# Three-slot ring for the rounded adjacency tiles, a four-unit buffer for the transposed user features, and a new matmul order in the last group

A Trainium2 kernel in raw Bass, reviewed for correctness before it was run.

## The reference

~~~python
import numpy as np
import jax
import jax.numpy as jnp
def _softmax(x, axis=-1):
    return jax.nn.softmax(x, axis=axis)
def _gelu(x):
    return jax.nn.gelu(x, approximate=True)
def _silu(x):
    return jax.nn.silu(x)
def _sigmoid(x):
    return jax.nn.sigmoid(x)
def _layernorm(x, axis=-1, eps=1e-05):
    m = jnp.mean(x, axis=axis, keepdims=True)
    v = jnp.var(x, axis=axis, keepdims=True)
    return (x - m) / jnp.sqrt(v + eps)
def _scatter_add(tgt, idx, src, axis=0):
    return tgt.at[idx].add(src)
def _segment_sum(src, seg, n):
    return jax.ops.segment_sum(src, seg, n)
kernel_name = 'mk_adj_preln_d1_adj_r2_bb32ed'
def setup_inputs(seed: int=0):
    np.random.seed(seed)
    _w = jnp.asarray
    def _rec_inputs():
        import jax
        import jax.numpy as jnp
        _gk = jax.random.key(seed)
        x = -8.776e-05 + 1 * jax.random.normal(jax.random.fold_in(_gk, 1), (10000, 128), jnp.float32)
        _a = jax.random.bernoulli(jax.random.fold_in(_gk, 2), 0.0016, (10000, 10000))
        _a = jnp.logical_or(_a, jnp.eye(10000, dtype=bool))
        _af = _a.astype(jnp.float32)
        _af = _af * jax.random.uniform(jax.random.fold_in(_gk, 3), (10000, 10000), jnp.float32, 0.05, 1)
        adj = _af
        return (x, adj)
    x, adj = _rec_inputs()
    def _L0_gnn_setup():
        import jax, jax.numpy as jnp
        import numpy as np
        N_USER = 10000
        N_ITEM = 10000
        HID = 128
        key = jax.random.key(seed)
        k1, k2, k3, k4, k5, k6, k7 = jax.random.split(key, 7)
        scale = 1.0 / np.sqrt(HID)
        return {'user_feat': jax.random.normal(k1, (N_USER, HID), dtype=jnp.float32), 'item_feat': jax.random.normal(k2, (N_ITEM, HID), dtype=jnp.float32), 'adj': jax.random.uniform(k3, (N_USER, N_ITEM), dtype=jnp.float32), 'W_item': jax.random.uniform(k4, (HID, HID), dtype=jnp.float32, minval=-scale, maxval=scale), 'b_item': jax.random.uniform(k5, (HID,), dtype=jnp.float32, minval=-scale, maxval=scale), 'W_user': jax.random.uniform(k6, (HID, HID), dtype=jnp.float32, minval=-scale, maxval=scale), 'b_user': jax.random.uniform(k7, (HID,), dtype=jnp.float32, minval=-scale, maxval=scale)}
    _L0_gnn_all = _L0_gnn_setup()
    _L0_gnn_in = {k: v for k, v in _L0_gnn_all.items() if k in ('item_feat', 'W_item', 'b_item', 'W_user', 'b_user')}
    del _L0_gnn_all
    return {'x': x, 'adj': adj, 'L0_gnn_item_feat': _L0_gnn_in['item_feat'], 'L0_gnn_W_item': _L0_gnn_in['W_item'], 'L0_gnn_b_item': _L0_gnn_in['b_item'], 'L0_gnn_W_user': _L0_gnn_in['W_user'], 'L0_gnn_b_user': _L0_gnn_in['b_user']}
def reference(x, adj, L0_gnn_item_feat, L0_gnn_W_item, L0_gnn_b_item, L0_gnn_W_user, L0_gnn_b_user):
    import jax
    import jax.numpy as jnp
    def _L0_gnn_ref(user_feat, item_feat, adj, W_item, b_item, W_user, b_user):
        import jax, jax.numpy as jnp
        import numpy as np
        N_USER = 10000
        N_ITEM = 10000
        HID = 128
        h = item_feat @ W_item.T + b_item
        b = user_feat @ W_user.T + b_user
        return jax.nn.relu(adj @ h + b)
    h = jnp.maximum(_layernorm(x, axis=-1), 0.0)
    x = x + _L0_gnn_ref(h, L0_gnn_item_feat, adj, L0_gnn_W_item, L0_gnn_b_item, L0_gnn_W_user, L0_gnn_b_user)
    return x
_drawn_inputs = setup_inputs
def setup_inputs(seed=0):
    import zlib
    import numpy as np
    out = dict(_drawn_inputs(seed))
    spreads = {}
    factors = {}
    for name, (base, spread) in spreads.items():
        noise = np.random.default_rng([zlib.crc32(name.encode()), seed]).standard_normal(out[name].shape)
        drawn = base * np.exp(spread * noise) if base else spread * noise
        out[name] = jnp.asarray(drawn.astype(out[name].dtype))
    for name, factor in factors.items():
        out[name] = (out[name] * factor).astype(out[name].dtype)
    return out
~~~

## The kernel before

This version passed the check below.

~~~python
from contextlib import ExitStack
import concourse.bass as bass
from concourse import mybir
P = 128
N_USER = 10000
N_ITEM = 10000
HID = 128
EPS = 1e-5
ACC_BANKS = 4
BANK_PITCH = 512
SLOT_W = ACC_BANKS * BANK_PITCH
BANK_W = 512
GROUP_W = ACC_BANKS * BANK_W
GROUPS = -(-N_USER // GROUP_W)
LAST_BANK_W = N_USER - (GROUPS * ACC_BANKS - 1) * BANK_W
BLOCK = 32
SLICES = HID // BLOCK
UNIT_BLOCKS = BANK_W // BLOCK
GROUP_BLOCKS = GROUP_W // BLOCK
WARM_BLOCKS = P // BLOCK
RING_GAP = 96
CHUNKS = N_ITEM // P
REM = N_ITEM - CHUNKS * P
A_SLOTS = 8
S_SLOTS = 4
PAIR = 2
ROWS_BLOCK = 64
REM_ROWS = 3 * REM + 2
REM_HI = 2 * REM
DMA_SCRATCH = 8192
REM_AFTER = 30
TRIO = 3
TRIOS = CHUNKS // TRIO
TRIO_W = TRIO * P
H_BANKS = 2
LEAD = 2
ITEM_SLOTS = 2
PIECE_TRIOS = 2
PIECES = TRIOS // PIECE_TRIOS
PIECE_W = PIECE_TRIOS * TRIO_W
PIECE_TILES = PIECE_TRIOS * TRIO
UNITS = ACC_BANKS
BODY = 12
H_REM_AT = 28
BU_AT = 24
WU_AT = 38
FREE = 1
QUARTERED = 2
HALVED = 10
ROWS_AT = 14
SMALL_AFTER = 18
PARTS = ACC_BANKS - 1
GATHERS = 2 * SLICES - 1
WARM_FIRST = 7
WARM_THEN = 4
LAST_TILES = 3
assert 0 < LAST_BANK_W <= BANK_W <= BANK_PITCH and BANK_W % BLOCK == 0 and SLICES * BLOCK == P
assert CHUNKS % TRIO == 0 and PIECES * PIECE_TRIOS == TRIOS
assert REM_ROWS <= ROWS_BLOCK and PAIR * ROWS_BLOCK <= P and ACC_BANKS % PAIR == 0
F32 = mybir.dt.float32
F32R = mybir.dt.float32r
ALU = mybir.AluOpType
ACT = mybir.ActivationFunctionType
AX_X = mybir.AxisListType.X
SUM_EVERY = 2
REM_EVERY = 4
FIRST = {"sum": 22, "mean": 33, "centre": 34, "square": 37, "sum_squares": 38, "wide_every": 4, "eps": 55, "sqrt": 57, "root": 58,
         "norm": (59, 63, 67, 72), "turned": (61, 65, 70, 74), "turned_lo": (62, 66, 71, 75), "user": (66, 77),
         "rem_round": 48, "rem_subtract": 50, "rem": 56}
LATER = {"sum": 6, "mean": 18, "centre": 19, "square": 22, "sum_squares": 23, "wide_every": 5, "eps": 44, "sqrt": 46, "root": 47,
         "norm": (52, 57, 62, 68), "turned": (55, 60, 66, 71), "turned_lo": (56, 61, 67, 72), "user": (62, 74),
         "rem_round": 32, "rem_subtract": 35, "rem": 46}
X_AT = 14
AHEAD = 2
def unit_at(c, at, every):
    k, rest = divmod(c - at, every)
    return k if rest == 0 and 0 <= k < UNITS else None
def unit_in(c, tiles):
    return tiles.index(c) if c in tiles else None
def at_of(g, step):
    return (FIRST if g == 0 else LATER)[step]
def bank_w(g, k):
    return LAST_BANK_W if g == GROUPS - 1 and k == ACC_BANKS - 1 else BANK_W
def blocks(g, k):
    return slice(k * UNIT_BLOCKS, k * UNIT_BLOCKS + -(-bank_w(g, k) // BLOCK))
def parts_of(g, c):
    if g > 0 or c >= QUARTERED + HALVED:
        return 1
    return ACC_BANKS if c < QUARTERED else ACC_BANKS // 2
def parts_before(c):
    return sum(parts_of(0, i) - 1 for i in range(c))
def group_w(g):
    return sum(bank_w(g, k) for k in range(ACC_BANKS))
def graph_layer(nc, adj_tiles, adj_rem, item_t, x_slices, x_t, w_item_and_bias, w_user_t, b_user, out_t):
    with ExitStack() as ctx:
        def sb(name, shape, dt=F32):
            return ctx.enter_context(nc.sbuf_tensor(name, shape, dt))
        def sem(name):
            return ctx.enter_context(nc.semaphore(name))
        wi_bi = sb("wi_bi", [P, 2, HID])
        wi, bi = wi_bi[:, 0, :], wi_bi[:, 1, :]
        wu_at = nc.sbuf_base
        wu = sb("wu", [P, HID])
        wu_lo = nc.alloc_sbuf_tensor_at("wu_lo", [P, HID], F32R, offset=wu_at)
        wu_hi = sb("wu_hi", [P, HID], F32R)
        sb("gap", [P, RING_GAP])
        hi_ring = sb("hi_ring", [P, S_SLOTS, SLOT_W], F32R)
        h_hi = sb("h_hi", [P, CHUNKS, HID], F32R)
        h_lo = sb("h_lo", [P, CHUNKS, HID], F32R)
        ring_at = nc.sbuf_base
        a_ring = sb("a_ring", [P, A_SLOTS, SLOT_W])
        lo_ring = nc.alloc_sbuf_tensor_at("lo_ring", [P, A_SLOTS, SLOT_W], F32R, offset=ring_at)
        rem_at = nc.sbuf_base
        a_rem = sb("a_rem", [P, PAIR, BANK_W])
        rem_parts = sb("rem_parts", [P, PAIR, BANK_W], F32R)
        turned_hi = nc.alloc_sbuf_tensor_at("turned_hi", [P, PAIR, BANK_W], F32R, offset=rem_at)
        turned_lo = nc.alloc_sbuf_tensor_at("turned_lo", [P, PAIR, BANK_W], F32R, offset=rem_at + PAIR * BANK_W * 4)
        h_rem = sb("h_rem", [P, HID], F32R)
        bu = sb("bu", [1, HID])
        bu_hi = sb("bu_hi", [1, HID], F32R)
        bu_lo = sb("bu_lo", [1, HID], F32R)
        items = sb("items", [P, ITEM_SLOTS, PIECE_W])
        items_rem = sb("items_rem", [P, REM])
        h_full = sb("h_full", [P, H_BANKS, TRIO, HID])
        h_full_rem_at = nc.sbuf_base
        h_full_rem = sb("h_full_rem", [REM, HID])
        h_rem_lo = nc.alloc_sbuf_tensor_at("h_rem_lo", [REM, HID], F32R, offset=h_full_rem_at)
        y_at = nc.sbuf_base
        y = sb("y", [P, ACC_BANKS, BANK_W])
        gathered = nc.alloc_sbuf_tensor_at("gathered", [P, SLICES, GROUP_BLOCKS], F32, offset=y_at + PARTS * BANK_W * 4)
        rows = sb("rows", [P, GROUP_BLOCKS, BLOCK])
        normed_t = sb("normed_t", [P, UNIT_BLOCKS, BLOCK])
        squares = normed_t
        stat = sb("stat", [P, 5, GROUP_BLOCKS])
        sums, var, std, inv, root = (stat[:, i, :] for i in range(5))
        banks = [[ctx.enter_context(nc.psum_tensor(f"acc{half}{k}", [P, 512], F32)) for k in range(ACC_BANKS)] for half in range(2)]
        h_banks, h_rem_bank, warm_bank = banks[1][2:4], banks[1][1], banks[1][0]
        def acc_of(g):
            return banks[g % 2]
        def columns_of(blocks_tile):
            return blocks_tile[:, :, :].rearrange("p b i -> p (b i)")
        w_item_loaded = sem("w_item_loaded")
        user_loaded = sem("user_loaded")
        item_loaded = [sem(f"item_loaded{i}") for i in range(ITEM_SLOTS)]
        item_first_loaded = sem("item_first_loaded")
        item_rem_loaded = sem("item_rem_loaded")
        a_loaded = [sem(f"a_loaded{s}") for s in range(A_SLOTS)]
        part_hi = sem("part_hi")
        part_lo = sem("part_lo")
        rem_loaded = sem("rem_loaded")
        rem_moved = sem("rem_moved")
        rem_hi_set = sem("rem_hi_set")
        rem_lo_set = sem("rem_lo_set")
        h_rem_lo_set = sem("h_rem_lo_set")
        bu_hi_set = sem("bu_hi_set")
        bu_lo_set = sem("bu_lo_set")
        wu_hi_set = sem("wu_hi_set")
        wu_lo_set = sem("wu_lo_set")
        turned_hi_set = sem("turned_hi_set")
        turned_lo_set = sem("turned_lo_set")
        rows_loaded = [sem(f"rows_loaded{k}") for k in range(UNITS)]
        warm_set = sem("warm_set")
        sums_gathered = sem("sums_gathered")
        squares_gathered = sem("squares_gathered")
        h_first_done = sem("h_first_done")
        h_first_summed = sem("h_first_summed")
        h_first_hi_set = sem("h_first_hi_set")
        h_first_lo_set = sem("h_first_lo_set")
        h_done = sem("h_done")
        h_summed = sem("h_summed")
        h_hi_set = sem("h_hi_set")
        h_lo_set = sem("h_lo_set")
        h_rem_done = sem("h_rem_done")
        h_rem_summed = sem("h_rem_summed")
        rem_set = sem("rem_set")
        hi_written = sem("hi_written")
        lo_written = sem("lo_written")
        hi_used = [sem(f"hi_used{s}") for s in range(S_SLOTS)]
        chunk_used = [sem(f"chunk_used{s}") for s in range(S_SLOTS)]
        acc_done = sem("acc_done")
        y_ready = [sem(f"y_ready{k}") for k in range(ACC_BANKS)]
        stored = sem("stored")
        last_stored = sem("last_stored")
        rem_used = sem("rem_used")
        chain = sem("chain")
        summed = sem("summed")
        mean_ready = sem("mean_ready")
        centred_ready = sem("centred_ready")
        squares_ready = sem("squares_ready")
        squares_summed = sem("squares_summed")
        var_summed = sem("var_summed")
        var_ready = sem("var_ready")
        std_ready = sem("std_ready")
        root_ready = sem("root_ready")
        normed_ready = sem("normed_ready")
        normed_t_ready = sem("normed_t_ready")
        user_done = sem("user_done")
        x_loaded = sem("x_loaded")
        block = ctx.enter_context(nc.Block())
        @block.sync
        def _(sp):
            def load_piece(piece):
                slot = piece % ITEM_SLOTS
                if piece >= ITEM_SLOTS:
                    sp.wait_ge(h_done, PIECE_TRIOS * (piece - ITEM_SLOTS + 1))
                sp.dma_start(items[:, slot, :], item_t[:, piece * PIECE_W:(piece + 1) * PIECE_W]).then_inc(item_loaded[slot], 16)
            def load_tile(g, c):
                n = g * CHUNKS + c
                s, old = n % A_SLOTS, n - A_SLOTS
                if old >= 0:
                    sp.wait_ge(chunk_used[old % S_SLOTS], old // S_SLOTS + 1)
                sp.dma_start(a_ring[:, s, 0:group_w(g)], adj_tiles[n, :, 0:group_w(g)]).then_inc(a_loaded[s], 16)
            def load_rem(g):
                if g > 0:
                    sp.wait_ge(user_done, UNITS * g)
                for k in range(ACC_BANKS):
                    row, n = k % PAIR * ROWS_BLOCK, BANK_W
                    sp.dma_start(a_rem[row:row + REM_ROWS, k // PAIR, 0:n], adj_rem[g * ACC_BANKS + k, :, 0:n]).then_inc(rem_loaded, 16)
            def load_small():
                sp.dma_start(items_rem[:, :], item_t[:, CHUNKS * P:N_ITEM]).then_inc(item_rem_loaded, 16)
                sp.dma_start(wu[:, :], w_user_t).then_inc(user_loaded, 16)
                sp.dma_start(bu[:, :], b_user).then_inc(user_loaded, 16)
            def store(k):
                sp.wait_ge(y_ready[k], GROUPS)
                sp.dma_start(out_t[GROUPS - 1, :, k, 0:BANK_W], y[:, k, 0:BANK_W]).then_inc(last_stored, 16)
            sp.dma_start(items[:, 0, 0:TRIO_W], item_t[:, 0:TRIO_W]).then_inc(item_first_loaded, 16)
            load_tile(0, 0)
            sp.dma_start(items[:, 0, TRIO_W:PIECE_W], item_t[:, TRIO_W:PIECE_W]).then_inc(item_loaded[0], 16)
            load_tile(0, 1)
            load_tile(0, 2)
            load_piece(1)
            for c in range(3, A_SLOTS):
                if c == PIECE_TILES:
                    load_piece(2)
                load_tile(0, c)
            for g in range(GROUPS):
                for c in range(CHUNKS):
                    if g == 0 and c == SMALL_AFTER:
                        load_small()
                    if c == REM_AFTER:
                        load_rem(g)
                    if g == 0 and c % PIECE_TILES == 0 and 2 <= c // PIECE_TILES < PIECES - 1:
                        load_piece(c // PIECE_TILES + 1)
                    if g > 0 or c >= A_SLOTS:
                        load_tile(g, c)
            for k in range(PARTS):
                store(k)
            sp.wait_ge(last_stored, 16 * ACC_BANKS)
        @block.gpsimd
        def _(pool):
            nc.gpsimd.memset(normed_t[:, 0:WARM_BLOCKS, :], 1.0).then_inc(warm_set, 1)
            def load_rows(g, k):
                pool.dma_start(rows[:, blocks(g, k), :], x_slices[g, :, blocks(g, k), :]).then_inc(rows_loaded[k], 16)
            def load_x(g, k):
                pool.dma_start(y[:, k, 0:bank_w(g, k)], x_t[g, :, k, 0:bank_w(g, k)]).then_inc(x_loaded, 16)
            def gather(arrived):
                pool.dma_start(gathered[:, 0, :], sums[:, :]).then_inc(arrived, 16)
                for turn in range(1, SLICES):
                    at = turn * BLOCK
                    pool.dma_start(gathered[0:P - at, turn, :], sums[at:P, :]).then_inc(arrived, 16)
                    pool.dma_start(gathered[P - at:P, turn, :], sums[0:at, :]).then_inc(arrived, 16)
            def gather_sums(g):
                pool.wait_ge(summed, UNITS * (g + 1))
                gather(sums_gathered)
            def gather_squares(g):
                pool.wait_ge(mean_ready, g + 1)
                pool.wait_ge(squares_summed, UNITS * (g + 1))
                gather(squares_gathered)
            def move_rem_weights():
                pool.wait_ge(h_rem_lo_set, 1)
                pool.wait_ge(bu_hi_set, 1)
                pool.wait_ge(bu_lo_set, 1)
                for part in range(PAIR):
                    row = part * ROWS_BLOCK
                    pool.dma_start(h_rem[row + REM:row + 2 * REM, :], h_rem_lo[:, :]).then_inc(rem_moved, 16)
                    pool.dma_start(h_rem[row + 3 * REM:row + 3 * REM + 1, :], bu_hi[:, :]).then_inc(rem_moved, 16)
                    pool.dma_start(h_rem[row + 3 * REM + 1:row + 3 * REM + 2, :], bu_lo[:, :]).then_inc(rem_moved, 16)
            for g in range(GROUPS):
                if g > 0:
                    for k in range(ACC_BANKS):
                        pool.wait_ge(y_ready[k], g)
                        pool.dma_start(out_t[g - 1, :, k, :], y[:, k, :]).then_inc(stored, 16)
                    pool.wait_ge(stored, g * (16 * ACC_BANKS))
                if g == 0:
                    for k in range(UNITS):
                        pool.wait_ge(hi_written, ROWS_AT + SUM_EVERY * k)
                        load_rows(0, k)
                for k in range(UNITS):
                    if k == (1 if g == 0 else 0):
                        gather_sums(g)
                    if k == PARTS:
                        gather_squares(g)
                        pool.wait_ge(var_summed, g + 1)
                    pool.wait_ge(hi_written, g * CHUNKS + X_AT + k * BODY)
                    load_x(g, k)
                    if (g, k) == (0, 1):
                        move_rem_weights()
                if g + 1 < GROUPS:
                    for k in range(UNITS):
                        pool.wait_ge(normed_t_ready, g * UNITS + k + 1)
                        load_rows(g + 1, k)
        @block.scalar
        def _(act):
            act.dma_start(wi_bi[:, :, :], w_item_and_bias).then_inc(w_item_loaded, 16)
            def tile_there(g, c):
                n = g * CHUNKS + c
                act.wait_ge(a_loaded[n % A_SLOTS], (n // A_SLOTS + 1) * 16)
            def slot_free(g, c):
                n = g * CHUNKS + c
                if n >= S_SLOTS:
                    act.wait_ge(lo_written, n - S_SLOTS + 1)
                    act.wait_ge(hi_used[n % S_SLOTS], n // S_SLOTS)
            def round_hi(g, c):
                n, cols = g * CHUNKS + c, slice(0, group_w(g))
                tile_there(g, c)
                slot_free(g, c)
                nc.scalar.copy(hi_ring[:, n % S_SLOTS, cols], a_ring[:, n % A_SLOTS, cols]).then_inc(hi_written, 1)
            def round_part(c, part, parts):
                s, r, w = c % A_SLOTS, c % S_SLOTS, GROUP_W // parts
                if part == 0:
                    tile_there(0, c)
                    slot_free(0, c)
                cols = slice(part * w, (part + 1) * w)
                nc.scalar.copy(hi_ring[:, r, cols], a_ring[:, s, cols]).then_inc(part_hi if part < parts - 1 else hi_written, 1)
            def h_first_round_hi():
                act.wait_ge(h_first_summed, 1)
                nc.scalar.copy(h_hi[:, 0, :], h_full[:, 0, 0, :]).then_inc(h_first_hi_set, 1)
            def h_round_hi(trio):
                if trio == 0:
                    act.wait_ge(h_summed, 1)
                    nc.scalar.copy(h_hi[:, 1:TRIO, :], h_full[:, 0, 1:TRIO, :]).then_inc(h_hi_set, 1)
                    return
                act.wait_ge(h_summed, trio + 1)
                nc.scalar.copy(h_hi[:, trio * TRIO:(trio + 1) * TRIO, :], h_full[:, trio % H_BANKS, :, :]).then_inc(h_hi_set, 1)
            def h_rem_round():
                act.wait_ge(h_rem_summed, 1)
                for part in range(PAIR):
                    for at in (0, REM_HI):
                        row = part * ROWS_BLOCK + at
                        nc.scalar.copy(h_rem[row:row + REM, :], h_full_rem[:, :]).then_inc(rem_set, 1)
            def bu_round():
                act.wait_ge(user_loaded, 2 * 16)
                nc.scalar.copy(bu_hi[:, :], bu[:, :]).then_inc(bu_hi_set, 1)
            def wu_round():
                nc.scalar.copy(wu_hi[:, :], wu[:, :]).then_inc(wu_hi_set, 1)
            def left_over_round(g, part):
                if part == 0:
                    act.wait_ge(rem_loaded, (g + 1) * (16 * ACC_BANKS))
                    if g > 0:
                        act.wait_ge(rem_used, g)
                rows_p = slice(part * ROWS_BLOCK, part * ROWS_BLOCK + REM_ROWS)
                nc.scalar.copy(rem_parts[rows_p, :, :], a_rem[rows_p, :, :]).then_inc(rem_hi_set, 1)
            def turned_round(g, k):
                u, n = g * UNITS + k, bank_w(g, k)
                act.wait_ge(normed_t_ready, u + 1)
                if k < PAIR:
                    act.wait_ge(rem_used, g + 1)
                else:
                    act.wait_ge(user_done, u - PAIR + 1)
                nc.scalar.copy(turned_hi[:, k % PAIR, 0:n], columns_of(normed_t)[:, 0:n]).then_inc(turned_hi_set, 1)
            def square(g, k):
                u, b = g * UNITS + k, blocks(g, k)
                n = b.stop - b.start
                act.wait_ge(centred_ready, u + 1)
                if k > 0:
                    act.wait_ge(squares_summed, u)
                elif g > 0:
                    act.wait_ge(turned_lo_set, u)
                nc.scalar.activation(squares[:, 0:n, :], rows[:, b, :], ACT.Square).then_inc(squares_ready, 1)
            def root_of_var(g):
                act.wait_ge(var_ready, g + 1)
                nc.scalar.activation(std, var, ACT.Sqrt).then_inc(std_ready, 1)
            for g in range(GROUPS):
                for c in range(CHUNKS):
                    parts = parts_of(g, c)
                    if parts > 1:
                        for part in range(parts):
                            if c == 0 and part == 0:
                                h_first_round_hi()
                            if c == 0 and part == 2:
                                h_round_hi(0)
                            round_part(c, part, parts)
                    else:
                        round_hi(g, c)
                    if g == 0 and c in (1, 4):
                        h_round_hi(1 if c == 1 else 2)
                    if g == 0 and c % TRIO == 0 and c >= 2 * TRIO and c // TRIO + 1 < TRIOS:
                        h_round_hi(c // TRIO + 1)
                    if g == 0 and c == BU_AT:
                        bu_round()
                    if g == 0 and c == H_REM_AT + 4:
                        h_rem_round()
                    if g == 0 and c == WU_AT:
                        wu_round()
                    if c - at_of(g, "rem_round") in (0, REM_EVERY):
                        left_over_round(g, (c - at_of(g, "rem_round")) // REM_EVERY)
                    k = unit_at(c, at_of(g, "square"), at_of(g, "wide_every"))
                    if k is not None:
                        square(g, k)
                    if c == at_of(g, "sqrt"):
                        root_of_var(g)
                    k = unit_in(c, at_of(g, "turned"))
                    if k is not None:
                        turned_round(g, k)
            act.wait_ge(y_ready[PARTS], GROUPS)
            act.dma_start(out_t[GROUPS - 1, :, PARTS, 0:LAST_BANK_W], y[:, PARTS, 0:LAST_BANK_W]).then_inc(last_stored, 16)
        @block.vector
        def _(dve):
            def subtract_lo(g, c):
                n, cols = g * CHUNKS + c, slice(0, group_w(g))
                s, r = n % A_SLOTS, n % S_SLOTS
                dve.wait_ge(hi_written, n + 1)
                nc.vector.tensor_tensor(lo_ring[:, s, cols], a_ring[:, s, cols], hi_ring[:, r, cols], ALU.subtract).then_inc(lo_written, 1)
            def subtract_part(c, part, parts):
                s, r, w = c % A_SLOTS, c % S_SLOTS, GROUP_W // parts
                if part < parts - 1:
                    dve.wait_ge(part_hi, parts_before(c) + part + 1)
                else:
                    dve.wait_ge(hi_written, c + 1)
                cols = slice(part * w, (part + 1) * w)
                nc.vector.tensor_tensor(lo_ring[:, s, cols], a_ring[:, s, cols], hi_ring[:, r, cols],
                                        ALU.subtract).then_inc(part_lo if part < parts - 1 else lo_written, 1)
            def h_first_add_bias():
                dve.wait_ge(h_first_done, 1)
                nc.vector.tensor_tensor(h_full[:, 0, 0, :], h_rem_bank[:, 0:HID], bi, ALU.add).then_inc(h_first_summed, 1)
            def h_first_subtract_lo():
                dve.wait_ge(h_first_hi_set, 1)
                nc.vector.tensor_tensor(h_lo[:, 0, :], h_full[:, 0, 0, :], h_hi[:, 0, :], ALU.subtract).then_inc(h_first_lo_set, 1)
            def h_add_bias(trio):
                dve.wait_ge(h_done, trio + 1)
                if trio >= H_BANKS:
                    dve.wait_ge(h_lo_set, trio - H_BANKS + 1)
                if trio == 0:
                    nc.vector.tensor_tensor(h_full[:, 0, 1:TRIO, :], h_banks[0][:, HID:TRIO_W].rearrange("p (c d) -> p c d", d=HID),
                                            bi.unsqueeze(1).broadcast_to([P, TRIO - 1, HID]), ALU.add).then_inc(h_summed, 1)
                    return
                nc.vector.tensor_tensor(h_full[:, trio % H_BANKS, :, :],
                                        h_banks[trio % H_BANKS][:, 0:TRIO_W].rearrange("p (c d) -> p c d", d=HID),
                                        bi.unsqueeze(1).broadcast_to([P, TRIO, HID]), ALU.add).then_inc(h_summed, 1)
            def h_subtract_lo(trio):
                dve.wait_ge(h_hi_set, trio + 1)
                if trio == 0:
                    nc.vector.tensor_tensor(h_lo[:, 1:TRIO, :], h_full[:, 0, 1:TRIO, :], h_hi[:, 1:TRIO, :],
                                            ALU.subtract).then_inc(h_lo_set, 1)
                    return
                nc.vector.tensor_tensor(h_lo[:, trio * TRIO:(trio + 1) * TRIO, :], h_full[:, trio % H_BANKS, :, :],
                                        h_hi[:, trio * TRIO:(trio + 1) * TRIO, :], ALU.subtract).then_inc(h_lo_set, 1)
            def h_rem_add_bias():
                dve.wait_ge(h_rem_done, 1)
                nc.vector.tensor_tensor(h_full_rem[:, :], h_rem_bank[0:REM, 0:HID], bi[0:REM, :], ALU.add).then_inc(h_rem_summed, 1)
            def h_rem_subtract_lo():
                dve.wait_ge(rem_set, 2 * PAIR)
                nc.vector.tensor_tensor(h_rem_lo[:, :], h_full_rem[:, :], h_rem[0:REM, :], ALU.subtract).then_inc(h_rem_lo_set, 1)
            def bu_subtract_lo():
                dve.wait_ge(bu_hi_set, 1)
                nc.vector.tensor_tensor(bu_lo[:, :], bu[:, :], bu_hi[:, :], ALU.subtract).then_inc(bu_lo_set, 1)
            def wu_subtract_lo():
                dve.wait_ge(wu_hi_set, 1)
                nc.vector.tensor_tensor(wu_lo[:, :], wu[:, :], wu_hi[:, :], ALU.subtract).then_inc(wu_lo_set, 1)
            def left_over_subtract(g, part):
                rows_p = slice(part * ROWS_BLOCK + REM_HI, part * ROWS_BLOCK + REM_HI + REM)
                dve.wait_ge(rem_hi_set, g * PAIR + part + 1)
                nc.vector.tensor_tensor(rem_parts[rows_p, :, :], a_rem[rows_p, :, :], rem_parts[rows_p, :, :],
                                        ALU.subtract).then_inc(rem_lo_set, 1)
            def turned_subtract(g, k):
                u, n = g * UNITS + k, bank_w(g, k)
                dve.wait_ge(turned_hi_set, u + 1)
                if k >= PAIR:
                    dve.wait_ge(user_done, u - PAIR + 1)
                nc.vector.tensor_tensor(turned_lo[:, k % PAIR, 0:n], columns_of(normed_t)[:, 0:n], turned_hi[:, k % PAIR, 0:n],
                                        ALU.subtract).then_inc(turned_lo_set, 1)
            def sum_rows(g, k):
                b = blocks(g, k)
                dve.wait_ge(rows_loaded[k], 16 * (g + 1))
                nc.vector.reduce_sum(sums[:, b], rows[:, b, :], AX_X).then_inc(summed, 1)
            def mean_step(g):
                n = blocks(g, UNITS - 1).stop
                dve.wait_ge(sums_gathered, GATHERS * 16 * (g + 1))
                nc.vector.reduce_sum(inv[:, 0:n], gathered[:, :, 0:n].rearrange("p s b -> p b s"), AX_X).then_inc(mean_ready, 1)
            def wide(b):
                return [P, b.stop - b.start, BLOCK]
            def centre(g, k):
                b = blocks(g, k)
                dve.wait_ge(mean_ready, g + 1)
                nc.vector.scalar_tensor_tensor(out=rows[:, b, :], in0=inv[:, b].unsqueeze(2).broadcast_to(wide(b)), scalar=-1.0 / HID,
                                               in1=rows[:, b, :], op0=ALU.mult, op1=ALU.add).then_inc(centred_ready, 1)
            def sum_squares(g, k):
                u, b = g * UNITS + k, blocks(g, k)
                n = b.stop - b.start
                dve.wait_ge(squares_ready, u + 1)
                nc.vector.reduce_sum(sums[:, b], squares[:, 0:n, :], AX_X).then_inc(squares_summed, 1)
            def add_eps(g):
                n = blocks(g, UNITS - 1).stop
                dve.wait_ge(squares_gathered, GATHERS * 16 * (g + 1))
                nc.vector.reduce_sum(root[:, 0:n], gathered[:, :, 0:n].rearrange("p s b -> p b s"), AX_X).then_inc(var_summed, 1)
                dve.wait_ge(var_summed, g + 1)
                nc.vector.tensor_scalar(var[:, 0:n], root[:, 0:n], 1.0 / HID, EPS, ALU.mult, ALU.add).then_inc(var_ready, 1)
            steps = 4
            def root_step(g):
                dve.wait_ge(std_ready, g + 1)
                nc.vector.reciprocal(inv, std).then_inc(chain, 1)
                dve.wait_ge(chain, g * steps + 1)
                nc.vector.tensor_tensor(root, inv, var, ALU.mult).then_inc(chain, 1)
                dve.wait_ge(chain, g * steps + 2)
                nc.vector.tensor_tensor(inv, root, std, ALU.add).then_inc(chain, 1)
                dve.wait_ge(chain, g * steps + 3)
                nc.vector.tensor_scalar(root, inv, 0.5, None, ALU.mult).then_inc(chain, 1)
                dve.wait_ge(chain, g * steps + 4)
                nc.vector.reciprocal(inv, root).then_inc(root_ready, 1)
            def norm(g, k):
                u, b = g * UNITS + k, blocks(g, k)
                n = b.stop - b.start
                dve.wait_ge(root_ready, g + 1)
                nc.vector.scalar_tensor_tensor(out=rows[:, b, :], in0=rows[:, b, :], scalar=0.0,
                                               in1=inv[:, b].unsqueeze(2).broadcast_to(wide(b)), op0=ALU.max,
                                               op1=ALU.mult).then_inc(normed_ready, 1)
                dve.wait_ge(normed_ready, u + 1)
                nc.vector.transpose(normed_t[:, 0:n, :], rows[:, b, :]).then_inc(normed_t_ready, 1)
            def empty(g, k):
                cols = y[:, k, 0:bank_w(g, k)]
                dve.wait_ge(x_loaded, 16 * ACC_BANKS * (g + 1))
                if k < PARTS:
                    dve.wait_ge(acc_done, g * PARTS + k + 1)
                else:
                    n = (g + 1) * CHUNKS - 1
                    dve.wait_ge(chunk_used[n % S_SLOTS], n // S_SLOTS + 1)
                nc.vector.scalar_tensor_tensor(out=cols, in0=acc_of(g)[k][:, 0:bank_w(g, k)], scalar=0.0, in1=cols,
                                               op0=ALU.max, op1=ALU.add).then_inc(y_ready[k], 1)
            dve.wait_ge(w_item_loaded, 16)
            h_first_add_bias()
            h_add_bias(0)
            for g in range(GROUPS):
                for c in range(CHUNKS):
                    parts = parts_of(g, c)
                    if parts > 1:
                        for part in range(parts):
                            if c == 0 and part == 0:
                                h_first_subtract_lo()
                            if c == 0 and part == 3:
                                h_subtract_lo(0)
                            subtract_part(c, part, parts)
                            if c == 1 and part == parts // 2 - 1:
                                h_add_bias(1)
                    else:
                        subtract_lo(g, c)
                    if g == 0:
                        if c == 2:
                            h_subtract_lo(1)
                        if c == 3:
                            h_add_bias(2)
                        if c == 4:
                            h_subtract_lo(2)
                            h_add_bias(3)
                        if c % TRIO == 0 and c >= 2 * TRIO and c // TRIO + 1 < TRIOS:
                            h_subtract_lo(c // TRIO + 1)
                        piece_at, part = c // PIECE_TILES * PIECE_TILES, c % PIECE_TILES - 1
                        if part in range(PIECE_TRIOS) and PIECE_TILES <= c < (PIECES - 1) * PIECE_TILES:
                            h_add_bias(piece_at // TRIO + LEAD + part)
                        if c == BU_AT + 1:
                            bu_subtract_lo()
                        if c == H_REM_AT + 1:
                            h_rem_add_bias()
                        if c == H_REM_AT + 5:
                            h_rem_subtract_lo()
                    elif c == AHEAD - 1:
                        empty(g - 1, 0)
                        empty(g - 1, 1)
                    elif c == AHEAD:
                        empty(g - 1, 2)
                        empty(g - 1, 3)
                    if g == 0 and c == WU_AT + 1:
                        wu_subtract_lo()
                    if c - at_of(g, "rem_subtract") in (0, REM_EVERY):
                        left_over_subtract(g, (c - at_of(g, "rem_subtract")) // REM_EVERY)
                    if c == at_of(g, "mean"):
                        mean_step(g)
                    if c == at_of(g, "eps"):
                        add_eps(g)
                    if c == at_of(g, "root"):
                        root_step(g)
                    k = unit_at(c, at_of(g, "sum"), SUM_EVERY)
                    if k is not None:
                        sum_rows(g, k)
                    k = unit_at(c, at_of(g, "centre"), at_of(g, "wide_every"))
                    if k is not None:
                        centre(g, k)
                    k = unit_at(c, at_of(g, "sum_squares"), at_of(g, "wide_every"))
                    if k is not None:
                        sum_squares(g, k)
                    k = unit_in(c, at_of(g, "norm"))
                    if k is not None:
                        norm(g, k)
                    k = unit_in(c, at_of(g, "turned_lo"))
                    if k is not None:
                        turned_subtract(g, k)
            for k in range(ACC_BANKS):
                empty(GROUPS - 1, k)
        @block.tensor
        def _(pe):
            def warm(times):
                for _ in range(times):
                    warm_in = normed_t[:, 0:WARM_BLOCKS, :].rearrange("p b i -> p (b i)")
                    nc.tensor.matmul(warm_bank[:, 0:P], warm_in, warm_in, start=True, stop=True, skip_group_check=True)
            def h_trio(trio):
                piece, part = divmod(trio, PIECE_TRIOS)
                slot, bank = piece % ITEM_SLOTS, h_banks[trio % H_BANKS]
                if trio == 0:
                    pe.wait_ge(item_first_loaded, 16)
                else:
                    pe.wait_ge(item_loaded[slot], 16 * (piece // ITEM_SLOTS + 1))
                if trio >= H_BANKS:
                    pe.wait_ge(h_summed, trio - H_BANKS + 1)
                for m in range(TRIO):
                    at = part * TRIO_W + m * P
                    out = h_rem_bank[:, 0:HID] if trio == 0 and m == 0 else bank[:, m * HID:(m + 1) * HID]
                    last = nc.tensor.matmul(out, items[:, slot, at:at + P], wi,
                                            start=(m == 0 or (trio, m) == (0, 1)), stop=True, skip_group_check=True)
                    if trio == 0 and m == 0:
                        last.then_inc(h_first_done, 1)
                last.then_inc(h_done, 1)
            def h_rem_product():
                pe.wait_ge(item_rem_loaded, 16)
                nc.tensor.matmul(h_rem_bank[0:REM, 0:HID], items_rem[:, :], wi,
                                 start=True, stop=True, skip_group_check=True).then_inc(h_rem_done, 1)
            def user_parts(g, k):
                u, n, out = g * UNITS + k, bank_w(g, k), acc_of(g)[k]
                if u == 0:
                    pe.wait_ge(wu_lo_set, 1)
                pe.wait_ge(turned_hi_set, u + 1)
                nc.tensor.matmul(out[:, 0:n], wu_lo[:, :], turned_hi[:, k % PAIR, 0:n], start=False, stop=False, skip_group_check=True)
                nc.tensor.matmul(out[:, 0:n], wu_hi[:, :], turned_hi[:, k % PAIR, 0:n], start=False, stop=False, skip_group_check=True)
                pe.wait_ge(turned_lo_set, u + 1)
                nc.tensor.matmul(out[:, 0:n], wu_hi[:, :], turned_lo[:, k % PAIR, 0:n], start=False, stop=False,
                                 skip_group_check=True).then_inc(user_done, 1)
            def left_over(g):
                if g == 0:
                    pe.wait_ge(rem_set, 2 * PAIR)
                    pe.wait_ge(rem_moved, 16 * 3 * PAIR)
                pe.wait_ge(rem_lo_set, PAIR * (g + 1))
                for k in range(ACC_BANKS):
                    row, n = k % PAIR * ROWS_BLOCK, bank_w(g, k)
                    rows_k = slice(row, row + REM_ROWS)
                    last = nc.tensor.matmul(acc_of(g)[k][:, 0:n], h_rem[rows_k, :], rem_parts[rows_k, k // PAIR, 0:n],
                                            start=False, stop=False, skip_group_check=True)
                last.then_inc(rem_used, 1)
            def tile(g, c, over=range(ACC_BANKS)):
                n, acc = g * CHUNKS + c, acc_of(g)
                s, r = n % A_SLOTS, n % S_SLOTS
                parts = parts_of(g, c)
                def of_rounded(k):
                    part, within = divmod(k, ACC_BANKS // parts)
                    if within == 0 and part < parts - 1:
                        pe.wait_ge(part_hi, parts_before(c) + part + 1)
                    elif within == 0:
                        pe.wait_ge(hi_written, n + 1)
                    if c == 0 and g > 1:
                        pe.wait_ge(y_ready[k], g - 1)
                    hi, out = hi_ring[:, r, k * BANK_W:k * BANK_W + bank_w(g, k)], acc[k][:, 0:bank_w(g, k)]
                    nc.tensor.matmul(out, h_lo[:, c, :], hi, start=(c == 0), stop=False, skip_group_check=True)
                    last = nc.tensor.matmul(out, h_hi[:, c, :], hi, start=False, stop=False, skip_group_check=True)
                    if k == PARTS:
                        last.then_inc(hi_used[r], 1)
                def of_remainder(k):
                    part, within = divmod(k, ACC_BANKS // parts)
                    if within == 0 and part < parts - 1:
                        pe.wait_ge(part_lo, parts_before(c) + part + 1)
                    elif within == 0:
                        pe.wait_ge(lo_written, n + 1)
                    lo = lo_ring[:, s, k * BANK_W:k * BANK_W + bank_w(g, k)]
                    last = nc.tensor.matmul(acc[k][:, 0:bank_w(g, k)], h_hi[:, c, :], lo, start=False, stop=(c == CHUNKS - 1),
                                            skip_group_check=True)
                    if k == PARTS:
                        last.then_inc(chunk_used[r], 1)
                    elif c == CHUNKS - 1:
                        last.then_inc(acc_done, 1)
                if g < GROUPS - 1:
                    for k in over:
                        of_rounded(k)
                    for k in over:
                        of_remainder(k)
                else:
                    for k in over:
                        of_rounded(k)
                        of_remainder(k)
            pe.wait_ge(warm_set, 1)
            warm(WARM_FIRST)
            pe.wait_ge(w_item_loaded, 16)
            h_trio(0)
            warm(WARM_THEN)
            for g in range(GROUPS):
                if g == 1:
                    pe.wait_ge(h_summed, TRIOS)
                    pe.wait_ge(h_rem_summed, 1)
                for c in range(CHUNKS):
                    if g == 0:
                        if c == 1:
                            h_trio(1)
                        if c in (TRIO, TRIO + 1):
                            h_trio(c - 1)
                        if c % PIECE_TILES == 0 and PIECE_TILES <= c < (PIECES - 1) * PIECE_TILES:
                            for part in range(PIECE_TRIOS):
                                h_trio(c // TRIO + LEAD + part)
                        if c == H_REM_AT:
                            h_rem_product()
                    pair = unit_in(c, at_of(g, "user"))
                    if pair is not None:
                        for k in range(pair * PAIR, (pair + 1) * PAIR):
                            user_parts(g, k)
                    if c == at_of(g, "rem"):
                        left_over(g)
                    if g == 0 and c == 0:
                        pe.wait_ge(h_first_lo_set, 1)
                    elif g == 0 and (c == 1 or c % TRIO == 0):
                        pe.wait_ge(h_lo_set, c // TRIO + 1)
                    if g < GROUPS - 1 or c < CHUNKS - LAST_TILES:
                        tile(g, c)
            for c in range(CHUNKS - LAST_TILES, CHUNKS):
                tile(GROUPS - 1, c, range(PARTS))
            for c in range(CHUNKS - LAST_TILES, CHUNKS):
                tile(GROUPS - 1, c, range(PARTS, ACC_BANKS))
def kernel(x, adj, L0_gnn_item_feat, L0_gnn_W_item, L0_gnn_b_item, L0_gnn_W_user, L0_gnn_b_user):
    import numpy as np
    import concourse.bacc as bacc
    from concourse.bass_utils import run_bass_kernel_spmd
    x, adj = np.asarray(x), np.asarray(adj)
    full = CHUNKS * P
    tiles = np.zeros((GROUPS * GROUP_W, CHUNKS, P), np.float32)
    tiles[:N_USER] = adj[:, :full].reshape(N_USER, CHUNKS, P)
    left = np.zeros((GROUPS * GROUP_W, REM), np.float32)
    left[:N_USER] = adj[:, full:]
    left_rows = np.ones((GROUPS * ACC_BANKS, REM_ROWS, BANK_W), np.float32)
    for part in range(3):
        left_rows[:, part * REM:(part + 1) * REM] = left.reshape(GROUPS * ACC_BANKS, BANK_W, REM).transpose(0, 2, 1)
    x_padded = np.zeros((GROUPS * GROUP_W, HID), np.float32)
    x_padded[:N_USER] = x
    arrays = {
        "adj_tiles": tiles.reshape(GROUPS, GROUP_W, CHUNKS, P).transpose(0, 2, 3, 1).reshape(GROUPS * CHUNKS, P, GROUP_W),
        "adj_rem": left_rows,
        "item_t": np.asarray(L0_gnn_item_feat).T,
        "x_slices": x_padded.reshape(GROUPS, GROUP_BLOCKS, BLOCK, SLICES, BLOCK).transpose(0, 3, 2, 1, 4).reshape(GROUPS, P, GROUP_BLOCKS, BLOCK),
        "x_t": x_padded.reshape(GROUPS, ACC_BANKS, BANK_W, HID).transpose(0, 3, 1, 2),
        "w_item_and_bias": np.stack([np.asarray(L0_gnn_W_item).T, np.tile(np.asarray(L0_gnn_b_item).reshape(1, HID), (P, 1))], axis=1),
        "w_user_t": np.asarray(L0_gnn_W_user).T,
        "b_user": np.asarray(L0_gnn_b_user).reshape(1, HID),
    }
    nc = bacc.Bacc("TRN2", target_bir_lowering=False, num_devices=1, dynamic_dma_scratch_size=DMA_SCRATCH)
    given, args = {}, []
    for name, a in arrays.items():
        a = np.ascontiguousarray(a)
        given[f"in_{name}"] = a
        args.append(nc.dram_tensor(f"in_{name}", a.shape, mybir.dt.from_np(a.dtype), kind="ExternalInput").ap())
    out_t = nc.dram_tensor("out_t", (GROUPS, HID, ACC_BANKS, BANK_W), F32, kind="ExternalOutput").ap()
    graph_layer(nc, *args, out_t)
    r = run_bass_kernel_spmd(nc, [given], core_ids=[0])
    return np.ascontiguousarray(r.results[0]["out_t"].transpose(0, 2, 3, 1).reshape(GROUPS * GROUP_W, HID)[:N_USER])
~~~

## The change

The change shrinks `hi_ring` from four slots to three and spends the freed 8 KiB per partition on a separate `turned_lo`. `turned_hi` and `turned_lo` then hold all four units of a group, so the user-feature product runs as one block of matmuls per group and the waits between pairs disappear. The norm, turn and user steps move to new tile indices. In the last group all products with the rounded half come before those with the remainder, short bank first, and the ring slot is released at the last rounded product.

~~~diff
--- before.py
+++ after.py
@@ -21,9 +21,9 @@
 RING_GAP = 96
 CHUNKS = N_ITEM // P
 REM = N_ITEM - CHUNKS * P
 A_SLOTS = 8
-S_SLOTS = 4
+S_SLOTS = 3
 PAIR = 2
 ROWS_BLOCK = 64
 REM_ROWS = 3 * REM + 2
 REM_HI = 2 * REM
@@ -64,12 +64,12 @@
 AX_X = mybir.AxisListType.X
 SUM_EVERY = 2
 REM_EVERY = 4
 FIRST = {"sum": 22, "mean": 33, "centre": 34, "square": 37, "sum_squares": 38, "wide_every": 4, "eps": 55, "sqrt": 57, "root": 58,
-         "norm": (59, 63, 67, 72), "turned": (61, 65, 70, 74), "turned_lo": (62, 66, 71, 75), "user": (66, 77),
+         "norm": (59, 63, 68, 73), "turned": (61, 65, 70, 75), "turned_lo": (62, 66, 71, 76), "user": 77,
          "rem_round": 48, "rem_subtract": 50, "rem": 56}
 LATER = {"sum": 6, "mean": 18, "centre": 19, "square": 22, "sum_squares": 23, "wide_every": 5, "eps": 44, "sqrt": 46, "root": 47,
-         "norm": (52, 57, 62, 68), "turned": (55, 60, 66, 71), "turned_lo": (56, 61, 67, 72), "user": (62, 74),
+         "norm": (52, 57, 62, 67), "turned": (54, 59, 64, 69), "turned_lo": (55, 60, 65, 70), "user": 72,
          "rem_round": 32, "rem_subtract": 35, "rem": 46}
 X_AT = 14
 AHEAD = 2
 def unit_at(c, at, every):
@@ -112,10 +112,10 @@
         lo_ring = nc.alloc_sbuf_tensor_at("lo_ring", [P, A_SLOTS, SLOT_W], F32R, offset=ring_at)
         rem_at = nc.sbuf_base
         a_rem = sb("a_rem", [P, PAIR, BANK_W])
         rem_parts = sb("rem_parts", [P, PAIR, BANK_W], F32R)
-        turned_hi = nc.alloc_sbuf_tensor_at("turned_hi", [P, PAIR, BANK_W], F32R, offset=rem_at)
-        turned_lo = nc.alloc_sbuf_tensor_at("turned_lo", [P, PAIR, BANK_W], F32R, offset=rem_at + PAIR * BANK_W * 4)
+        turned_hi = nc.alloc_sbuf_tensor_at("turned_hi", [P, UNITS, BANK_W], F32R, offset=rem_at)
+        turned_lo = sb("turned_lo", [P, UNITS, BANK_W], F32R)
         h_rem = sb("h_rem", [P, HID], F32R)
         bu = sb("bu", [1, HID])
         bu_hi = sb("bu_hi", [1, HID], F32R)
         bu_lo = sb("bu_lo", [1, HID], F32R)
@@ -352,13 +352,10 @@
                 nc.scalar.copy(rem_parts[rows_p, :, :], a_rem[rows_p, :, :]).then_inc(rem_hi_set, 1)
             def turned_round(g, k):
                 u, n = g * UNITS + k, bank_w(g, k)
                 act.wait_ge(normed_t_ready, u + 1)
-                if k < PAIR:
-                    act.wait_ge(rem_used, g + 1)
-                else:
-                    act.wait_ge(user_done, u - PAIR + 1)
-                nc.scalar.copy(turned_hi[:, k % PAIR, 0:n], columns_of(normed_t)[:, 0:n]).then_inc(turned_hi_set, 1)
+                act.wait_ge(rem_used, g + 1)
+                nc.scalar.copy(turned_hi[:, k, 0:n], columns_of(normed_t)[:, 0:n]).then_inc(turned_hi_set, 1)
             def square(g, k):
                 u, b = g * UNITS + k, blocks(g, k)
                 n = b.stop - b.start
                 act.wait_ge(centred_ready, u + 1)
@@ -464,11 +461,11 @@
                                         ALU.subtract).then_inc(rem_lo_set, 1)
             def turned_subtract(g, k):
                 u, n = g * UNITS + k, bank_w(g, k)
                 dve.wait_ge(turned_hi_set, u + 1)
-                if k >= PAIR:
-                    dve.wait_ge(user_done, u - PAIR + 1)
-                nc.vector.tensor_tensor(turned_lo[:, k % PAIR, 0:n], columns_of(normed_t)[:, 0:n], turned_hi[:, k % PAIR, 0:n],
+                if g > 0:
+                    dve.wait_ge(user_done, g * UNITS)
+                nc.vector.tensor_tensor(turned_lo[:, k, 0:n], columns_of(normed_t)[:, 0:n], turned_hi[:, k, 0:n],
                                         ALU.subtract).then_inc(turned_lo_set, 1)
             def sum_rows(g, k):
                 b = blocks(g, k)
                 dve.wait_ge(rows_loaded[k], 16 * (g + 1))
@@ -626,12 +623,12 @@
                 u, n, out = g * UNITS + k, bank_w(g, k), acc_of(g)[k]
                 if u == 0:
                     pe.wait_ge(wu_lo_set, 1)
                 pe.wait_ge(turned_hi_set, u + 1)
-                nc.tensor.matmul(out[:, 0:n], wu_lo[:, :], turned_hi[:, k % PAIR, 0:n], start=False, stop=False, skip_group_check=True)
-                nc.tensor.matmul(out[:, 0:n], wu_hi[:, :], turned_hi[:, k % PAIR, 0:n], start=False, stop=False, skip_group_check=True)
+                nc.tensor.matmul(out[:, 0:n], wu_lo[:, :], turned_hi[:, k, 0:n], start=False, stop=False, skip_group_check=True)
+                nc.tensor.matmul(out[:, 0:n], wu_hi[:, :], turned_hi[:, k, 0:n], start=False, stop=False, skip_group_check=True)
                 pe.wait_ge(turned_lo_set, u + 1)
-                nc.tensor.matmul(out[:, 0:n], wu_hi[:, :], turned_lo[:, k % PAIR, 0:n], start=False, stop=False,
+                nc.tensor.matmul(out[:, 0:n], wu_hi[:, :], turned_lo[:, k, 0:n], start=False, stop=False,
                                  skip_group_check=True).then_inc(user_done, 1)
             def left_over(g):
                 if g == 0:
                     pe.wait_ge(rem_set, 2 * PAIR)
@@ -657,9 +654,9 @@
                         pe.wait_ge(y_ready[k], g - 1)
                     hi, out = hi_ring[:, r, k * BANK_W:k * BANK_W + bank_w(g, k)], acc[k][:, 0:bank_w(g, k)]
                     nc.tensor.matmul(out, h_lo[:, c, :], hi, start=(c == 0), stop=False, skip_group_check=True)
                     last = nc.tensor.matmul(out, h_hi[:, c, :], hi, start=False, stop=False, skip_group_check=True)
-                    if k == PARTS:
+                    if k == (PARTS if g < GROUPS - 1 else PARTS - 1):
                         last.then_inc(hi_used[r], 1)
                 def of_remainder(k):
                     part, within = divmod(k, ACC_BANKS // parts)
                     if within == 0 and part < parts - 1:
@@ -675,14 +672,14 @@
                         last.then_inc(acc_done, 1)
                 if g < GROUPS - 1:
                     for k in over:
                         of_rounded(k)
-                    for k in over:
-                        of_remainder(k)
                 else:
-                    for k in over:
+                    pe.wait_ge(hi_written, n + 1)
+                    for k in sorted(over, key=lambda k: k != PARTS):
                         of_rounded(k)
-                        of_remainder(k)
+                for k in over:
+                    of_remainder(k)
             pe.wait_ge(warm_set, 1)
             warm(WARM_FIRST)
             pe.wait_ge(w_item_loaded, 16)
             h_trio(0)
@@ -701,11 +698,10 @@
                             for part in range(PIECE_TRIOS):
                                 h_trio(c // TRIO + LEAD + part)
                         if c == H_REM_AT:
                             h_rem_product()
-                    pair = unit_in(c, at_of(g, "user"))
-                    if pair is not None:
-                        for k in range(pair * PAIR, (pair + 1) * PAIR):
+                    if c == at_of(g, "user"):
+                        for k in range(UNITS):
                             user_parts(g, k)
                     if c == at_of(g, "rem"):
                         left_over(g)
                     if g == 0 and c == 0:
~~~

## The check

The check is the build for the chip, then a run in the instruction-level simulator with its race detector on. The run must end, and the outputs must be finite and agree with the reference within bounds. The ways it can end:

A. it passes
B. a data race: two accesses to the same memory (SBUF, PSUM or DRAM) that nothing orders, a PSUM bank conflict among them
C. a semaphore race: a wait that different increments can meet, or an increment or clear that is not ordered with a wait and can change what the wait sees
D. deadlock or hang: instructions wait on each other for ever, whether the build finds the cycle, the simulator stops, or the run times out
E. NaN or inf turns up in an output or on the way
F. wrong values: finite, but they differ from the reference by more than the check allows
G. a read of memory that was never written or still holds another tile's data, or an access out of bounds
H. the build refuses the kernel: no space, an operand or instruction that the hardware rules do not allow, or a check of the builder such as low-precision accumulation
I. the chip stops the program with an error

## The review, before the run

**SBUF space.** `hi_ring` drops from 32768 to 24576 bytes per partition, and `turned_lo` adds 4 × 512 × 4 = 8192. The total stays at 220352, plus 8192 of scratch, against 229376. `turned_hi` at `rem_at` spans exactly `a_rem` (4096) and `rem_parts` (4096).

**`hi_ring` with three slots.** ACT writes tile n after `lo_written >= n - S_SLOTS + 1` (DVE has read the old tile) and `hi_used[n % S_SLOTS] >= n // S_SLOTS` (PE has read it). Each tile increments its slot once, so the counts match. `chunk_used` uses the same modulus: the final tile n = 389 has slot 2 and needs 130, and tiles 2, 5, …, 389 number 130.

**`hi_used` in the last group.** The rounded order is 3, 0, 1, 2, so the increment on `PARTS - 1` follows every read of the slot in an ordinary tile. Tiles 75–77 are split: the increment fires in the first pass, while bank 3 still reads the slot in the second. This deserves the least trust. `LAST_TILES` is 3, so these tiles fill three different slots, and no later `round_hi` exists to overwrite them. The second pass does not increment again.

**Waits in the new order.** `of_rounded(3)` has within = 3 and would not wait. The added `pe.wait_ge(hi_written, n + 1)` covers it. `lo_written` is awaited at k = 0 in the first pass, so bank 3 is covered later. `y_ready[k]` is still awaited per bank at c = 0.

**`turned_hi` over `a_rem` and `rem_parts`.** ACT writes any unit only after `rem_used >= g + 1`. That follows PE's last read of `rem_parts`, which in turn waited for DVE through `rem_lo_set`. In the other direction, `load_rem(g)` waits for `user_done >= UNITS * g`. That implies all turned reads by PE, and DVE's reads through `turned_lo_set`. ACT's rewrite of `rem_parts` waits for `rem_loaded`, hence for the same point.

**`turned_lo`.** DVE's `user_done >= g * UNITS` protects the previous group's reads. Group 0 has no earlier reader. Columns 0:n are written before 0:n are read, including n = 272.

**`normed_t`.** `norm(k)` has no wait for ACT's copy of unit k−1. It relies on DVE having run `turned_subtract(k-1)`, which waits for `turned_hi_set`. FIRST gives 62 < 63, 66 < 68, 71 < 73; LATER gives 55 < 57, 60 < 62, 65 < 67. The next group's `square` waits for `turned_lo_set`.

**Deadlock under the shorter ring.** PE before tile e can await ACT or DVE work only up to tile e + 2.
- User at 77 needs DVE 76 and ACT 75. ACT reaches 76 once tile 73 is used.
- User at 72 needs DVE 70.
- Left-over at 56 and 46 needs DVE 54 and 39.
- `h_lo_set` before tile c, for c a multiple of 3 from 9, comes from DVE tile c − 3.
- At the start, tile 3 needs DVE tile 2, and ACT tile 3 needs only tile 0 released.
- ACT's turned steps at 61, 65, 70, 75 follow norms at 59, 63, 68, 73; LATER leaves the same gap of two tiles.
- Pool waits on `hi_written` never exceed the tile at which DVE needs the result.

**PSUM.** User matmuls at c = 77 (group 0) and 72 use `start=False` after tile 0 has opened each bank and before the last tile closes it. `acc_done` still fires in order 0, 1, 2. DVE's final `empty` reads a finished bank while PE works in others. The PSUM page of the Trainium skill requires engines to stay apart by bank and quadrant, and this order does.

**Numerics.** The same products are summed in a slightly different order in fp32, so there is no material change.

Chances: A 90%, B 4%, C 1%, D 2%, E 0.5%, F 1%, G 0.5%, H 0.7%, I 0.3%.
Forecast: A

## The result

The version passed the check. It also gave the right result on a Trainium2 chip.

## An earlier try

An earlier version of this change failed with a data race:

~~~text
RaceCondition: Single-core race (core 0)
READ(hi_ring) without proper synchronization with prior op WRITE(hi_ring) which is Activation instruction #407, but this READ is only synchronized with Activation instructions through #406.
Prior Instruction I-2550 : ACT TensorCopy wait:S[hi_used0]>=104 out=[dt.float32r@hi_ring_set:[[6144, 128], [1, 1808]]] in=[dt.float32@a_ring_set:[[16384, 128], [1, 1808]]]  update:S[hi_written]++1
Current Instruction I-8948 :  PE Matmult wait:S[y_ready3]>=3 out=[dt.float32@acc03_set:[[512, 128], [1, 272]]] in=[dt.float32r@hi_ring_set+1536:[[6144, 128], [1, 272]], dt.float32r@h_lo_set:[[9984, 128], [1, 128]]] start_tensor_calc=True stop_tensor_calc=False tile_size=(128, 128) tile_position=(0, 0) 
~~~

From that version to this one:

~~~diff
--- before.py
+++ after.py
@@ -655,7 +655,7 @@
                     hi, out = hi_ring[:, r, k * BANK_W:k * BANK_W + bank_w(g, k)], acc[k][:, 0:bank_w(g, k)]
                     nc.tensor.matmul(out, h_lo[:, c, :], hi, start=(c == 0), stop=False, skip_group_check=True)
                     last = nc.tensor.matmul(out, h_hi[:, c, :], hi, start=False, stop=False, skip_group_check=True)
-                    if k == (PARTS if g < GROUPS - 1 or len(over) == 1 else PARTS - 1):
+                    if k == (PARTS if g < GROUPS - 1 else PARTS - 1):
                         last.then_inc(hi_used[r], 1)
                 def of_remainder(k):
                     part, within = divmod(k, ACC_BANKS // parts)
@@ -674,6 +674,7 @@
                     for k in over:
                         of_rounded(k)
                 else:
+                    pe.wait_ge(hi_written, n + 1)
                     for k in sorted(over, key=lambda k: k != PARTS):
                         of_rounded(k)
                 for k in over:
~~~

## Which parts matter

Each of these was run through the same check:

- the change without its part at lines 356 to 360 (from `if k < PAIR:`) of the kernel before: deadlocked ("DeadlockException: Deadlock detected! / simulate(): machine quiescent with 42 timeline(s) still parked — deadlock: /   core 0 I-1487: parked on SemWait { wait: SyncWait { sync_type: semaphore, id: 173, ant_name: Some("user_done"), wait_mode: sem_ge_imm, wait_value: Some(1), wait_reg: None }, receive_overhead_ns: 8 }")
- the change without its part at lines 468 to 633 (from `if k >= PAIR:`) of the kernel before: deadlocked ("DeadlockException: Deadlock detected! / simulate(): machine quiescent with 49 timeline(s) still parked — deadlock: /   core 0 I-1508: parked on SemWait { wait: SyncWait { sync_type: semaphore, id: 146, ant_name: Some("lo_written"), wait_mode: sem_ge_imm, wait_value: Some(73), wait_reg: None }, receive_overhead_ns: 4 }")

## Why

**Bank 3 first in the last group.** `of_rounded` emits its `hi_written` wait only when `within == 0`. With `parts` = 1, k = 3 gives `divmod(3, 4)` = (0, 3), so bank 3 has no `hi_written` wait of its own. The new order `sorted(over, key=lambda k: k != PARTS)` puts bank 3 first.

The earlier try lacked `pe.wait_ge(hi_written, n + 1)` and raced. Its PE read is 272 columns wide, targets `acc03` and has `start_tensor_calc=True`. Only the last group's bank 3 at c = 0 fits, so n = 4 × 78 = 312. The ACT write waits for `hi_used0` at 104 = 312 // 3, the same tile. The added wait orders the two.

The earlier try also differed in the `hi_used` condition. That condition orders a later overwrite after a read, not this read after its write. Its extra increments came in the second pass over tiles 75 to 77, after which ACT waits on no `hi_used`. Their effect alone was not run.

**Release of `hi_ring` slots.** In an ordinary last-group tile the rounded order is 3, 0, 1, 2, so `PARTS - 1` is the last read. The Trainium skill's TensorE page says matmuls complete in program order, so that one increment covers all four banks.

Tiles 75 to 77 release their slot before bank 3 reads it in the second pass. They are n = 387, 388 and 389, in slots 0, 1 and 2, and no `round_hi` follows. With `LAST_TILES` = 4, tile n = 386 would share slot 2 with n = 389 and lose that protection (not run).

**One user step needs four units of storage.** `user_parts` for all units of group 0 now runs before tile 77. Two runs show that both engines' old waits had to go.

- With the old `turned_round`, ACT stops at unit 2, placed after `round_hi` of tile 70, for `user_done` at 2 − 2 + 1 = 1. The message shows that wait. PE's `user_parts` comes after tile 71, which needs `hi_written` at 72. ACT's `round_hi` of tile 71 would supply it, and in ACT's code it comes after the stopped wait.
- With the old `turned_subtract` and the old indices in `user_parts`, DVE stops at unit 2, after `subtract_lo` of tile 71, again for `user_done` at 1. `lo_written` stays at 72. The message shows a wait for 73. PE's tile 72 needs that value before `user_parts`, and so does ACT's `round_hi` of tile 75. The printed line names no engine.

Dropping those waits is sound because each unit has its own slot. `act.wait_ge(rem_used, g + 1)` keeps all of `turned_hi` off `a_rem` and `rem_parts` until PE has used `rem_parts`, which comes after DVE's last read of both. `dve.wait_ge(user_done, g * UNITS)` protects `turned_lo` from one group to the next. The next `load_rem` waits for `UNITS * g`.

**`normed_t`.** `norm` has no wait for ACT's copy of the previous unit. It relies on `turned_subtract` of that unit coming earlier on DVE. The tables keep this: 62 < 63, 66 < 68, 71 < 73, and 55 < 57, 60 < 62, 65 < 67. In one tile `norm` is issued before `turned_subtract`, so an equal index would break the order (not run).

**Three slots without a deadlock.** PE before tile 77 needs DVE's tile 76, hence ACT's tile 76, which in `hi_ring` needs tile 73 released. The passing run confirms that the schedule ends.

**Not settled.** No run isolates the shorter ring, the shifted `norm` indices or the release at `PARTS - 1`. Whether the change is faster is not shown.

## On a chip

The version gave the right result on a Trainium2 chip, so nothing is left open for that run. A simulator pass alone would leave open whether the simulator models chip hazards such as the hang of Vector instructions whose two SBUF inputs start in different quadrants. That hazard rests on the Trainium skill's page on VectorE perf modes; in the code both inputs of `turned_subtract` start at partition 0, and nothing shown says whether the simulator models this hazard.

## The review in hindsight

The forecast was right. The deciding step was "`of_rounded(3)` has within = 3 and would not wait. The added `pe.wait_ge(hi_written, n + 1)` covers it." The earlier try, which lacked that line, raced at exactly that read.

The deadlock step also holds. It placed the user step at 77 against DVE 76 and ACT 75 and counted how far ACT can run with three slots.

One gap remains. The review shows that the new `turned_hi` and `turned_lo` waits are sufficient, but never says that the old per-pair waits would now form a cycle. Both runs with a part left out ended that way, and the tile indices 70, 71 and 77 show it in the code.

The place named as least trusted, the release on split tiles, was closed correctly by counting slots. The passing run includes it, but no run shown isolates it.

## What to carry to other kernels

When a loop is reordered, check which iteration carries the wait: a wait emitted only for the first index of a part does not protect an index that now runs before it. When several small consumer steps are merged into one later step, check on every engine that the buffers are wide enough, that no producer still waits on the early steps, and that a wait still guards the next reuse of each buffer; the old wait left behind on either engine deadlocked here. For each wait on the merged step, find in code order what the consumer still needs from the waiting engine before it gets there.
